# A change to a kernel

A Trainium2 kernel in raw Bass. Each change is traced through the code before it is run; then its result is given, and at the end why.

## The inputs

From the reference program:

~~~python
kernel_name = 'mk_vit_tower_cls_d1_tok_img768_r4_b27b77'
~~~

The reference program's inputs, by name, type and shape:

~~~text
x: float32 [64, 3, 224, 224]
cls_tok: float32 [1, 1, 192]
L0_tok_W_proj: float32 [192, 768]
L0_tok_b_proj: float32 [192]
L0_attn_wq: float32 [4, 192, 192]
L0_attn_wk: float32 [4, 192, 192]
L0_attn_wv: float32 [4, 192, 192]
L0_attn_wo: float32 [4, 192, 192]
L0_attn_w_gate: float32 [192, 768]
L0_attn_w_up: float32 [192, 768]
L0_ffn_gate_w: float32 [192, 4]
L0_ffn_gate_b: float32 [4]
L0_ffn_gate_center: float32 [4]
L0_ffn_w1: float32 [4, 192, 768]
L0_ffn_b1: float32 [4, 768]
L0_ffn_w2: float32 [4, 768, 192]
L0_ffn_b2: float32 [4, 192]
~~~

## The kernel

This version passes the check below. Parts that the changes do not touch are left out, as marked.

~~~python
from contextlib import ExitStack
import concourse.bass as bass
from concourse import mybir
F32 = mybir.dt.float32
F16 = mybir.dt.float16
ALU = mybir.AluOpType
ACT = mybir.ActivationFunctionType
AX_X = mybir.AxisListType.X
IMGS = 64
PAIR = 2
STEPS = IMGS // PAIR
TOK = 197
TP = PAIR * TOK
D = 192
KB = 96
DB = D // KB
PATCH = 768
PKT = PATCH // 128
E = 4
HD = 16
G = E * D // KB
HG = KB // HD
HU = HG // 2
HP = HG // 2
KS, QS = 3, 2
VW = 2 * HD + 1
WIN = 64
HID = 768
HM = HID // 128
ROWS = (128, TOK - 128)
QW = (0, 128)
KW0 = (0, TOK - 2 * 69)
KWN = (128, 138)
UNITS = G * 8
WSCALE = 256.0
INV = 1.0 / WSCALE
# ... lines 37 to 40 left out
def tile_of(tt):
    half, img = tt // 2, tt % 2
    return half, img, TOK * img + 128 * half, ROWS[half]
def unit_of(u):
    return u // 8, u // 4 % 2, u // 2 % 2, u % 2
def twos_of(g):
    return [(0, 3, 3 * (g // 3), g % 3)] if g < 6 else [(0, 2, 6, g - 6), (2, 1, g, 2)]
def vit_layer(nc, x_t, wp, tok_bias, wqkv, wo, wgu, gate_w, gate_bc, w1, b1, w2, b2, ident, mask_id,
              masks, out):
    with ExitStack() as ctx:
        def sb(name, shape, dt=F32):
            return ctx.enter_context(nc.sbuf_tensor(name, shape, dt))
        def sem(name):
            return ctx.enter_context(nc.semaphore(name))
        wp_s = sb("wp_s", [128, 2, PKT, D], F16)
        wqkv_s = sb("wqkv_s", [128, 2, 3, 2, E * D], F16)
        wgu_s = sb("wgu_s", [128, 2, 2 * E, 2 * D], F16)
        w1_s = sb("w1_s", [128, 2, 2, E, HID], F16)
        w2_s = sb("w2_s", [128, 2, E, HM, D], F16)
        gate_s = sb("gate_s", [128, 2, 2, E], F16)
        b2_s = sb("b2_s", [E, 2, D], F16)
        b1_s = sb("b1_s", [128, E, HM])
        tok_bias_s = sb("tok_bias_s", [128, 2, D])
# ... lines 64 to 68 left out
        x_s = sb("x_s", [128, 2, PKT, TP], F16)
        h_next = sb("h_next", [128, 4, D])
        h = sb("h", [128, 4, D])
        z = sb("z", [128, 4, 256])
        zt1 = sb("zt1", [128, 3, TP], F16)
        zt2 = sb("zt2", [128, 3, TP], F16)
# ... lines 75 to 84 left out
        ot = qt_f[:].rearrange("p (e c t) -> p e c t", e=E, c=4)
# ... lines 86 to 88 left out
        XR, PR = 4, 3
        p_s = sb("p_s", [128, XR * HU * KWN[1]])
        sig = p_s[:, 0:4 * D].rearrange("p (t d) -> p t d", t=4)
        gated = p_s[:, 4 * D:8 * D].rearrange("p (t d) -> p t d", t=4)
        smin = sb("smin", [128, XR, HU])
        pt = sb("pt", [128, PR, 2, HU * KWN[1]], F16)
# ... lines 95 to 102 left out
        GR = 3
        gel = sb("gel", [128, GR, TP])
        ht_f = sb("ht_f", [128, 2 * HM * TP], F16)
        ht = ht_f[:].rearrange("p (s m t) -> p s m t", s=2, m=HM)
        x_raw = ht_f[:].bitcast(F32).rearrange("p (k t) -> p k t", k=PKT)
        acc = sb("acc", [128, 4, D])
        bank = [ctx.enter_context(nc.psum_tensor(f"bank{n}", [128, 512], F32)) for n in range(8)]
        const_in = sem("const_in")
        stage_in = sem("stage_in")
        x_in = sem("x_in")
        y_out = sem("y_out")
# ... lines 114 to 120 stand in the diff
            x_hi x_lo""".split()
        S = {n: sem(n) for n in names}
        nums = sorted(s.num for s in S.values())
        assert nums == list(range(nums[0], nums[0] + len(nums)))
# ... lines 125 to 146 left out
        ]
        D_PASSES = ((0, 0, 0), (0, 0, 1), (1, 0, 0), (0, 1, 2), (1, 1, 2))
        def product(psum, passes):
# ... lines 150 to 160 stand in the diff
                if ready:
                    pe.wait_ge(S[ready], tt + 1)
                for blk in range(2):
                    mm = nc.tensor.transpose(bank[b0 + blk][:, c0:c0 + rows],
                                             z[0:rows, tt, 128 * blk:128 * blk + 128], ident_s[0:rows, 0:rows])
            mm.then_inc(S[done], 1)
        def high_of(act, b0, target, done, his):
            act.wait_ge(S[done], 1)
            for blk in range(2):
                nc.scalar.copy(target[:, 2 * blk, :], bank[b0 + blk][:, 0:TP]).then_inc(S[his], 1)
        def low_of(dve, b0, target, his, los):
            dve.wait_ge(S[his], 1)
            nc.vector.tensor_tensor(target[:, 1, :], bank[b0][:, 0:TP], target[:, 0, :],
                                    ALU.subtract).then_inc(S[los], 1)
            dve.wait_ge(S[his], 2)
            nc.vector.tensor_tensor(target[64:128, 2, :], bank[b0 + 1][64:128, 0:TP], target[64:128, 2, :],
                                    ALU.subtract).then_inc(S[los], 1)
        class Chain:
            def __init__(self, dve):
                self.dve, self.n = dve, 0
            def __call__(self, ins):
                self.n += 1
                ins.then_inc(S["dve_own"], 1)
                self.dve.wait_ge(S["dve_own"], self.n)
        def moments(chain, src, tt):
            half, img, _, rows = tile_of(tt)
            chain(nc.vector.bn_stats(stats[0:rows, tt, :], src[0:rows, tt, :]))
            chain(nc.vector.bn_aggr(mv[0:rows, tt, :], stats[0:rows, tt, :]))
            if img == 1:
                nc.vector.tensor_scalar(veps[0:rows, 2 * half:2 * half + 2], mv[0:rows, tt - 1:tt + 1, 1],
                                        LN_EPS, None, ALU.add).then_inc(S["var_ready"], 1)
        def inverse_std(pool, times):
            for half in range(2):
                t0, rows = 2 * half, ROWS[half]
                pool.wait_ge(S["var_ready"], 2 * times + half + 1)
                nc.gpsimd.tensor_tensor(rstd[0:rows, t0:t0 + 2], veps[0:rows, t0:t0 + 2],
                                        power[0:rows, t0:t0 + 2], ALU.pow).then_inc(S["rstd_ready"], 1)
        def normalise(dve, times, src, z, ready, tt):
            half, _, _, rows = tile_of(tt)
            dve.wait_ge(S["rstd_ready"], 2 * times + half + 1)
            for z0, z_n, s0 in ((0, D, 0), (D, 64, 128)):
                ins = nc.vector.tensor_scalar(z[0:rows, tt, z0:z0 + z_n], src[0:rows, tt, s0:s0 + z_n],
# ... lines 203 to 218 stand in the diff
                mm = product(bank[6][0:rows, E * tt:E * tt + E],
                             [(zt2[:, zi, c0:c0 + rows], gate_s[:, s, blk, :]) for s, blk, zi in D_PASSES])
            mm.then_inc(S["lg_mm"], 1)
        def choose(dve, chain):
            dve.wait_ge(S["lg_mm"], 1)
            for half in range(2):
                rows, t0 = ROWS[half], 2 * half
# ... lines 226 to 239 left out
                nc.vector.tensor_scalar(onehot_inv[0:rows, t0:t0 + 2, :], oh, INV, None,
                                        ALU.mult).then_inc(S["onehot_ready"], 1)
        def turn_onehot(pe):
# ... lines 243 to 247 left out
            mm.then_inc(S["oht_mm"], 1)
        def copy_onehot(dve):
            dve.wait_ge(S["oht_mm"], 1)
            nc.vector.tensor_copy(oht[:], bank[7][0:E, 0:TP]).then_inc(S["oht_ready"], 1)
        def bias2(pe):
            pe.wait_ge(S["oht_ready"], 1)
            for tt in range(4):
                half, img, c0, rows = tile_of(tt)
                mm = product(bank[6 + half][0:rows, D * img:D * img + D],
                             [(oht[:, c0:c0 + rows], b2_s[:, s, :]) for s in range(2)])
                if img == 1:
                    mm.then_inc(S["b2_mm"], 1)
        def add_bias2(dve):
# ... lines 261 to 310 stand in the diff
            for tt in range(4):
                half, img, _, rows = tile_of(tt)
                sp.wait_ge(S["acc_ready"], 2 + 4 * (E - 1) + tt + 1)
                sp.dma_start(out[pair, img, 128 * half:128 * half + rows, :],
                             acc[0:rows, tt, :]).then_inc(y_out, 16)
        with nc.Block() as block:
            @block.sync
            def _(sp):
                sp.dma_start(x_raw, x_t[0]).then_inc(x_in, 16)
                consts = [(ident_s, ident), (mask_id_s, mask_id), (masks_s, masks),
                          (tok_bias_s, tok_bias), (b1_s, b1)]
                sp.dma_start(gate_bc_s[:], gate_bc).then_inc(y_out, 16)
                sp.dma_start(wo_raw, wo).then_inc(const_in, 16)
                sp.dma_start(wgu_raw, wgu).then_inc(const_in, 16)
                for n, (stage, c0, cols, rows, src, _, _, free) in enumerate(splits):
                    if free:
                        sp.wait_ge(split_lo, free)
                    sp.dma_start(stage[0:rows, c0:c0 + cols], src).then_inc(stage_in, 16)
                    sp.wait_ge(stage_in, 16 * (n + 1))
                for dst, src in consts:
                    sp.dma_start(dst[:], src).then_inc(const_in, 16)
                sp.wait_ge(const_in, 16 * (2 + len(consts)))
            @block.scalar
            def _(act):
                for n, (stage, c0, cols, rows, _, target, scale, _) in enumerate(splits):
                    act.wait_ge(stage_in, 16 * (n + 1))
                    nc.scalar.activation(target(0), stage[0:rows, c0:c0 + cols], ACT.Copy,
                                         scale=scale).then_inc(split_hi, 1)
                for g in range(2 * E):
                    act.wait_ge(merge_mm, g + 1)
                    nc.scalar.activation(wgu_s[:, 0, g, :], bank[g][:, 0:2 * D], ACT.Copy,
                                         scale=WSCALE).then_inc(split_hi, 1)
                act.wait_ge(x_in, 16)
                nc.scalar.copy(x_s[:, 0], x_raw).then_inc(split_hi, 1)
            @block.vector
            def _(dve):
                for n, (stage, c0, cols, rows, _, target, scale, _) in enumerate(splits):
                    dve.wait_ge(split_hi, n + 1)
                    nc.vector.scalar_tensor_tensor(out=target(1), in0=stage[0:rows, c0:c0 + cols],
                                                   scalar=scale, in1=target(0), op0=ALU.mult,
                                                   op1=ALU.subtract).then_inc(split_lo, 1)
                for g in range(2 * E):
                    dve.wait_ge(split_hi, len(splits) + g + 1)
                    nc.vector.scalar_tensor_tensor(out=wgu_s[:, 1, g, :], in0=bank[g][:, 0:2 * D],
                                                   scalar=WSCALE, in1=wgu_s[:, 0, g, :], op0=ALU.mult,
                                                   op1=ALU.subtract).then_inc(split_lo, 1)
                dve.wait_ge(split_hi, len(splits) + 2 * E + 1)
                nc.vector.tensor_tensor(x_s[:, 1], x_raw, x_s[:, 0], ALU.subtract).then_inc(split_lo, 1)
                dve.wait_ge(split_lo, 4)
                nc.vector.memset(v[:, :, :, :, 2 * HD:VW], 1.0)
                nc.vector.memset(power[:], -0.5)
                for e in range(E):
                    nc.vector.memset(rank_s[:, e:e + 1], float(E - e))
            @block.tensor
            def _(pe):
                pe.wait_ge(const_in, 16 * 2)
                for g in range(2 * E):
                    e, i0 = g // 2, g % 2 * 128
                    for k in range(DB):
                        mm = nc.tensor.matmul(bank[g][:, 0:2 * D], wo_raw[:, k, e, i0:i0 + 128],
                                              wgu_raw[:, e * DB + k, :], start=(k == 0), stop=(k == DB - 1))
                    mm.then_inc(merge_mm, 1)
        with nc.Block() as block:
            @block.sync
            def _(sp):
# ... lines 376 to 383 stand in the diff
                high_of(act, 4, zt1, "z1t_mm", "z1t_hi")
            @block.gpsimd
            def _(pool):
                inverse_std(pool, 0)
# ... lines 388 to 403 stand in the diff
                return bank[n % PB][0:ROWS[j // 4], 0:2 * D]
            return bank[n % PB][0:KB, 0:TP]
        def proj_target(n, part):
            kind, j = proj[n]
            if kind == "v":
                half, img, _, rows = tile_of(j // 2)
                return v[0:rows, img, 2 * half, 24 * (j % 2):24 * (j % 2) + 24, part * HD:part * HD + HD]
            return (kt if kind == "k" else qt)[:, j, part, :]
        def proj_src(n):
            p = proj_psum(n)
            return p.rearrange("p (h d) -> p h d", d=HD) if proj[n][0] == "v" else p
        def proj_scale(n):
# ... lines 416 to 423 stand in the diff
        def split_heads(ap):
            return ap.rearrange("p (h k) -> p h k", h=HU)
        def shift_on_dve(u):
# ... lines 427 to 443 stand in the diff
            with nc.Block(no_gpsimd_drain=True) as block:
                @block.sync
                def _(sp):
                    def stack(g):
                        sp.wait_ge(S["proj_lo"], len(proj) if g >= 3 else 2 * 3)
# ... lines 449 to 471 left out
                def _(pe):
                    turn(pe, z, None, 6, "z2t_mm")
                    for n, (kind, j) in enumerate(proj):
# ... lines 475 to 481 left out
                        if n >= PB:
                            pe.wait_ge(S["proj_lo"], n - PB + 1)
                        if kind == "v":
                            _, _, c0, rows = tile_of(j // 2)
                            w0 = 2 * D * (j % 2)
                            passes = [(zt1[:, zi, c0:c0 + rows], wqkv_s[:, s, 2, blk, w0:w0 + 2 * D])
                                      for s, blk, zi in D_PASSES]
                        else:
                            m = 0 if kind == "q" else 1
                            passes = [(wqkv_s[:, s, m, blk, KB * j:KB * j + KB], zt1[:, zi, :])
                                      for s, blk, zi in D_PASSES]
                        product(proj_psum(n), passes).then_inc(S["proj_mm"], 1)
                    def scores(u):
                        g, half, hh, img = unit_of(u)
                        q0, rows = TOK * img + QW[half], ROWS[half]
                        k0, kn = TOK * img + KW0[half], KWN[half]
                        if u % 8 == 0:
# ... lines 499 to 504 stand in the diff
                                         start=True, stop=False)
                        for two, j0, j1 in ((0, 0, 2), (1, 2, 3)) if hh == 0 else ((1, 0, 1), (2, 1, 3)):
                            h0 = HU * hh
                            mm = nc.tensor.matmul(ps[:, j0 * kn:j1 * kn], qst[:, g % QS, two, q0:q0 + rows],
                                                  kst[:, g % KS, h0 + j0:h0 + j1, k0:k0 + kn],
                                                  start=False, stop=(j1 == HU))
                        mm.then_inc(S["scores_mm"], 1)
                    def turn_p(u):
                        _, half, _, _ = unit_of(u)
                        rows, kn, nk = ROWS[half], KWN[half], (128, 69)[half]
# ... lines 515 to 522 stand in the diff
                    def times_v(u):
                        g, half, hh, img = unit_of(u)
# ... lines 525 to 530 stand in the diff
                            pe.wait_ge(S["o_copied"], w)
                        for j in range(HU):
                            head = HG * g + HU * hh + j
                            passes = []
                            for b in range(1 + half):
                                c = ((1 + half) * j + b) * nk
                                passes += [(pt[0:nk, u % PR, s, c:c + rows], v[0:nk, img, half + b, head, :])
                                           for s in range(2)]
                            mm = product(o_bank(rows)[:, img, HU * hh + j, :], passes)
# ... lines 540 to 591 stand in the diff
                        nc.scalar.activation(proj_target(n, 0), proj_src(n), ACT.Copy,
                                             scale=proj_scale(n)).then_inc(S["proj_hi"], 1)
                        if n == PB:
                            act.wait_ge(x_in, 16 * i + 32)
                            nc.scalar.copy(x_s[:, 0], x_raw).then_inc(S["x_hi"], 1)
                    for s in range(PIPE):
                        w = window_at(s, LAG_OC)
                        if w is not None:
# ... lines 600 to 603 left out
                            nc.scalar.copy(o_raw[0:rows, w % 2], o_bank(rows)).then_inc(S["o_copied"], 1)
                        u = s - LAG_T
                        if 0 <= u < UNITS:
                            half = unit_of(u)[1]
                            nk, n = (128, 69)[half], HU * KWN[half]
# ... lines 609 to 615 stand in the diff
                            rows, kn = ROWS[half], KWN[half]
                            if shift_on_dve(s):
                                act.wait_ge(S["shifted"], 1 + sum(shift_on_dve(j) for j in range(s)))
                                ins = nc.scalar.activation(p_slot(s), p_slot(s), ACT.Exp, scale=-1.0)
                            else:
                                act.wait_ge(S["min_ready"], s + 1)
                                if s >= XR:
                                    act.wait_ge(S["pt_mm"], s - XR + 1)
                                for j in range(HU):
                                    ins = nc.scalar.activation(
# ... lines 626 to 647 stand in the diff
                        half, g = w % 2, w // 2
                        e, gp, rows = g // 2, g % 2, ROWS[half]
                        o = o_e[0:rows, e % 2, 2 * half:2 * half + 2]
# ... lines 651 to 654 left out
                        nc.gpsimd.tensor_tensor(mine, o_raw[0:rows, w % 2, :, :, 0:HD],
                                                o_raw[0:rows, w % 2, :, :, HD:2 * HD],
                                                ALU.add).then_inc(S["o_summed"], 1)
# ... lines 658 to 660 left out
                        if gp == 1:
                            twice = o[:, :, D:256].rearrange("p t (h d) -> p t h d", d=HD)
                            nc.gpsimd.tensor_tensor(twice, mine[:, :, 2:HG], rcp[:, :, 2:HG].broadcast_to(
                                [rows, PAIR, HG - 2, HD]), ALU.mult).then_inc(S["o_twice"], 1)
                            pool.wait_ge(S["o_twice"], 2 * e + half + 1)
                        nc.gpsimd.tensor_tensor(mine, mine, rcp.broadcast_to([rows, PAIR, HG, HD]),
# ... lines 667 to 679 stand in the diff
                    low_of(dve, 6, zt2, "z2t_hi", "z2t_lo")
                    for n in range(len(proj)):
                        dve.wait_ge(S["proj_hi"], n + 1)
                        nc.vector.scalar_tensor_tensor(out=proj_target(n, 1), in0=proj_src(n),
                                                       scalar=proj_scale(n), in1=proj_target(n, 0),
                                                       op0=ALU.mult, op1=ALU.subtract).then_inc(S["proj_lo"], 1)
                        if n == AT_CHOOSE:
                            choose(dve, chain)
# ... lines 688 to 693 stand in the diff
                        if s < UNITS:
                            half = unit_of(s)[1]
                            rows, kn = ROWS[half], KWN[half]
                            ps = split_heads(bank[s % 2][0:rows, 0:HU * kn])
# ... lines 698 to 700 left out
                            if shift_on_dve(s):
# ... lines 702 to 704 left out
                                nc.vector.tensor_tensor(split_heads(p_slot(s)), ps,
                                                        least.unsqueeze(2).broadcast_to([rows, HU, kn]),
                                                        ALU.subtract).then_inc(S["shifted"], 1)
                        u = s - LAG_T
                        if 0 <= u < UNITS:
# ... lines 710 to 716 stand in the diff
                        if w is not None:
                            rows = ROWS[w % 2]
                            dve.wait_ge(S["o_copied"], w + 1)
                            if w >= 2:
# ... lines 721 to 760 stand in the diff
            def _(sp):
                store(sp, STEPS - 1)
                sp.wait_ge(y_out, 64 * STEPS + 80)
            @block.tensor
            def _(pe):
                turn(pe, z, None, 6, "z2t_mm")
                pe.wait_ge(S["z2t_lo"], 2)
# ... lines 768 to 794 stand in the diff
    import numpy as np
    f = np.float32
    def rows(a, kb):
# ... lines 798 to 811 left out
        for two, n, j0, row in twos_of(g):
# ... lines 813 to 818 left out
    for half in range(2):
# ... lines 820 to 853 left out
~~~

## The check

Each version is built for the chip and then run in the instruction-level simulator with its race detector on. The run must end, and the outputs must be finite and agree with the reference within bounds. A version can fail by a data race, a semaphore race, a deadlock, NaN or inf, wrong values, a read of memory that it has not written, or a refusal by the build. The simulator fills memory that was never written with NaN and refuses most reads of bytes that still belong to an earlier tile.

## Change 1, to the kernel above

~~~diff
--- before.py
+++ after.py
@@ -114,7 +114,7 @@
         split_hi = sem("split_hi")
         split_lo = sem("split_lo")
         merge_mm = sem("merge_mm")
-        names = """patch_mm z1_ready z2_ready z1t_mm z1t_hi z1t_lo z2t_mm z2t_hi z2t_lo var_ready rstd_ready
+        names = """patch_mm embedded z1_ready z2_ready z1t_mm z1t_hi z1t_lo z2t_mm z2t_hi z2t_lo var_ready rstd_ready
             proj_mm proj_hi proj_lo v_dup stacked0 stacked1 stacked2 scores_mm min_ready shifted p_ready pt_mm pt_hi pt_lo pv_mm
             o_copied o_summed o_rcp_ready o_twice o_ready ot_mm ot_hi ot_lo gu_mm sig_ready dve_own h_moved
             lg_mm onehot_ready oht_mm oht_ready b2_mm acc_ready hid_mm gel_ready ht_hi ht_lo ffn_mm
@@ -150,11 +150,21 @@
             for n, (stat, mov) in enumerate(passes):
                 mm = nc.tensor.matmul(psum, stat, mov, start=(n == 0), stop=(n == len(passes) - 1))
             return mm
-        def patch_tile(tt):
+        PATCH_BANK, PATCH_PARTS = 2, 3
+        def patch_psum(tt):
+            return bank[PATCH_BANK][0:tile_of(tt)[3], D * (tt % 2):D * (tt % 2) + D]
+        def patch_part(pe, n):
+            tt, part = divmod(n, PATCH_PARTS)
             _, _, c0, rows = tile_of(tt)
-            product(bank[tt][0:rows, 0:D], [(x_s[:, s, k, c0:c0 + rows], wp_s[:, m, k, :])
-                                            for k in range(PKT) for s, m in ((0, 0), (0, 1), (1, 0))]
-                    ).then_inc(S["patch_mm"], 1)
+            if part == 0 and tt >= 2:
+                pe.wait_ge(S["embedded"], tt - 1)
+            passes = [(x_s[:, s, k, c0:c0 + rows], wp_s[:, m, k, :])
+                      for k in range(PKT) for s, m in ((0, 0), (0, 1), (1, 0))]
+            size = len(passes) // PATCH_PARTS
+            for p in range(size * part, size * part + size):
+                mm = nc.tensor.matmul(patch_psum(tt), *passes[p], start=(p == 0), stop=(p == len(passes) - 1))
+            if part == PATCH_PARTS - 1:
+                mm.then_inc(S["patch_mm"], 1)
         def turn(pe, z, ready, b0, done):
             for tt in range(4):
                 _, _, c0, rows = tile_of(tt)
@@ -203,16 +213,10 @@
                                               mv[0:rows, tt, 0:1], rstd[0:rows, tt:tt + 1], ALU.subtract,
                                               ALU.mult)
             ins.then_inc(S[ready], 1)
-        def embed(dve, chain):
-            for tt in range(4):
-                half, _, _, rows = tile_of(tt)
-                dve.wait_ge(S["patch_mm"], tt + 1)
-                chain(nc.vector.scalar_tensor_tensor(out=h_next[0:rows, tt, :], in0=bank[tt][0:rows, 0:D],
-                                                     scalar=INV, in1=tok_bias_s[0:rows, half, :],
-                                                     op0=ALU.mult, op1=ALU.add))
-                moments(chain, h_next, tt)
-            for tt in range(4):
-                normalise(dve, 0, h_next, z, "z1_ready", tt)
+        def add_token_bias(tt):
+            half, _, _, rows = tile_of(tt)
+            return nc.vector.scalar_tensor_tensor(out=h_next[0:rows, tt, :], in0=patch_psum(tt), scalar=INV,
+                                                  in1=tok_bias_s[0:rows, half, :], op0=ALU.mult, op1=ALU.add)
         def logits():
             for tt in range(4):
                 _, _, c0, rows = tile_of(tt)
@@ -261,50 +265,69 @@
             for half in range(2):
                 rows, t0 = ROWS[half], 2 * half
                 dve.wait_ge(S["b2_mm"], half + 1)
-                nc.vector.tensor_tensor(acc[0:rows, t0:t0 + 2, :], acc[0:rows, t0:t0 + 2, :],
+                nc.vector.tensor_tensor(acc[0:rows, t0:t0 + 2, :], h[0:rows, t0:t0 + 2, :],
                                         bank[6 + half][0:rows, 0:2 * D].rearrange("p (t d) -> p t d", t=2),
                                         ALU.add).then_inc(S["acc_ready"], 1)
-        def hidden_mm(pe, e):
-            for m in range(HM):
-                a = HM * e + m
-                if a >= 2:
-                    pe.wait_ge(S["gel_ready"], a - 1)
-                product(bank[5 + a % 2][:, 0:TP], [(w1_s[:, s, blk, e, 128 * m:128 * m + 128], zt2[:, zi, :])
-                                                   for s, blk, zi in D_PASSES]).then_inc(S["hid_mm"], 1)
-        def hidden_act(act, e):
-            for m in range(HM):
-                a = HM * e + m
-                act.wait_ge(S["hid_mm"], a + 1)
-                if a >= GR:
-                    act.wait_ge(S["ht_lo"], a - GR + 1)
-                nc.scalar.activation(gel[:, a % GR, :], bank[5 + a % 2][:, 0:TP], ACT.Gelu,
-                                     bias=b1_s[:, e, m:m + 1], scale=INV).then_inc(S["gel_ready"], 1)
-        def hidden_split(dve, e, in_loop):
-            for m in range(HM):
-                a = HM * e + m
-                dve.wait_ge(S["gel_ready"], a + 1)
-                if m == 0 and e == 0 and in_loop:
-                    dve.wait_ge(S["x_lo"], 1)
-                if m == 0 and e >= 1:
-                    dve.wait_ge(S["ffn_mm"], 4 * e)
-                nc.vector.tensor_copy(ht[:, 0, m, :], gel[:, a % GR, :]).then_inc(S["ht_hi"], 1)
-                dve.wait_ge(S["ht_hi"], a + 1)
-                nc.vector.tensor_tensor(ht[:, 1, m, :], gel[:, a % GR, :], ht[:, 0, m, :],
-                                        ALU.subtract).then_inc(S["ht_lo"], 1)
+        HID_BANK, OUT_BANK, EARLY = 6, 4, 2
+        def hidden_mm(pe, a):
+            e, m = divmod(a, HM)
+            if a >= 2:
+                pe.wait_ge(S["gel_ready"], a - 1)
+            product(bank[HID_BANK + a % 2][:, 0:TP],
+                    [(w1_s[:, s, blk, e, 128 * m:128 * m + 128], zt2[:, zi, :]) for s, blk, zi in D_PASSES]
+                    ).then_inc(S["hid_mm"], 1)
         def expert_mm(pe, b):
             e, tt = b // 4, b % 4
             _, _, c0, rows = tile_of(tt)
             pe.wait_ge(S["ht_lo"], HM * (e + 1))
-            pe.wait_ge(S["acc_ready"], 2 + b)
-            product(bank[7][0:rows, 0:D], [(ht[:, s, m, c0:c0 + rows], w2_s[:, w, e, m, :])
-                                           for m in range(HM) for s, w in ((0, 0), (0, 1), (1, 0))]
+            pe.wait_ge(S["acc_ready"], 2 + max(b - 1, 0))
+            product(bank[OUT_BANK + b % 2][0:rows, 0:D], [(ht[:, s, m, c0:c0 + rows], w2_s[:, w, e, m, :])
+                                                          for m in range(HM) for s, w in ((0, 0), (0, 1), (1, 0))]
                     ).then_inc(S["ffn_mm"], 1)
+        def experts_pe(pe):
+            for m in range(HM):
+                hidden_mm(pe, m)
+            for e in range(E):
+                if e + 1 < E:
+                    for m in range(EARLY):
+                        hidden_mm(pe, HM * (e + 1) + m)
+                for tt in range(4):
+                    expert_mm(pe, 4 * e + tt)
+                if e + 1 < E:
+                    for m in range(EARLY, HM):
+                        hidden_mm(pe, HM * (e + 1) + m)
+        def gelu(act, a):
+            e, m = divmod(a, HM)
+            act.wait_ge(S["hid_mm"], a + 1)
+            if a >= GR:
+                act.wait_ge(S["ht_lo"], a - GR + 1)
+            nc.scalar.activation(gel[:, a % GR, :], bank[HID_BANK + a % 2][:, 0:TP], ACT.Gelu,
+                                 bias=b1_s[:, e, m:m + 1], scale=INV).then_inc(S["gel_ready"], 1)
+        def hidden_high(act, a):
+            act.wait_ge(S["gel_ready"], a + 1)
+            nc.scalar.copy(ht[:, 0, a % HM, :], gel[:, a % GR, :]).then_inc(S["ht_hi"], 1)
+        def experts_act(act):
+            for e in range(E):
+                for m in range(EARLY):
+                    gelu(act, HM * e + m)
+                if e >= 1:
+                    act.wait_ge(S["ffn_mm"], 4 * e)
+                for m in range(EARLY):
+                    hidden_high(act, HM * e + m)
+                for m in range(EARLY, HM):
+                    gelu(act, HM * e + m)
+                    hidden_high(act, HM * e + m)
+        def hidden_low(pool, e):
+            for a in range(HM * e, HM * e + HM):
+                pool.wait_ge(S["ht_hi"], a + 1)
+                nc.gpsimd.tensor_tensor(ht[:, 1, a % HM, :], gel[:, a % GR, :], ht[:, 0, a % HM, :],
+                                        ALU.subtract).then_inc(S["ht_lo"], 1)
         def add_expert(dve, b):
             e, tt = b // 4, b % 4
             rows = tile_of(tt)[3]
             dve.wait_ge(S["ffn_mm"], b + 1)
             dve.wait_ge(S["acc_ready"], 2 + b)
-            nc.vector.scalar_tensor_tensor(out=acc[0:rows, tt, :], in0=bank[7][0:rows, 0:D],
+            nc.vector.scalar_tensor_tensor(out=acc[0:rows, tt, :], in0=bank[OUT_BANK + b % 2][0:rows, 0:D],
                                            scalar=onehot_inv[0:rows, tt, e:e + 1], in1=acc[0:rows, tt, :],
                                            op0=ALU.mult, op1=ALU.add).then_inc(S["acc_ready"], 1)
         def store(sp, pair):
@@ -376,8 +399,8 @@
                 sp.dma_start(x_raw, x_t[1]).then_inc(x_in, 16)
             @block.tensor
             def _(pe):
-                for tt in range(4):
-                    patch_tile(tt)
+                for n in range(4 * PATCH_PARTS):
+                    patch_part(pe, n)
                 turn(pe, z, "z1_ready", 4, "z1t_mm")
             @block.scalar
             def _(act):
@@ -388,16 +411,25 @@
             @block.vector
             def _(dve):
                 nc.vector.memset(kst, 0.0)
-                embed(dve, Chain(dve))
+                chain = Chain(dve)
+                for tt in range(4):
+                    dve.wait_ge(S["patch_mm"], tt + 1)
+                    add_token_bias(tt).then_inc(S["embedded"], 1)
+                    dve.wait_ge(S["embedded"], tt + 1)
+                    moments(chain, h_next, tt)
+                for tt in range(4):
+                    normalise(dve, 0, h_next, z, "z1_ready", tt)
                 low_of(dve, 4, zt1, "z1t_hi", "z1t_lo")
                 dve.wait_ge(S["z1t_mm"], 1)
                 nc.vector.memset(z[:], 0.0)
-                nc.vector.memset(acc[:], 0.0)
+                nc.vector.memset(h[:], 0.0)
         nc.all_engine_barrier(sems_to_clear=per_turn)
         qk = [(kind, j) for j in range(G) for kind in ("k", "q")]
         proj = qk[:6] + [("v", n) for n in range(8)] + qk[6:]
         v_first, PB = 6, 6
         AT_LOGITS, AT_CHOOSE, AT_ONEHOT, AT_BIAS2, AT_ADD2 = 4, 6, 12, 16, 19
+        def last_use(b):
+            return max(n for n in range(len(proj)) if n % PB == b) + 1
         def proj_psum(n):
             kind, j = proj[n]
             if kind == "v":
@@ -416,8 +448,10 @@
             return -INV * HD ** -0.5 if proj[n][0] == "q" else INV
         def stacks_done(g):
             return sum(16 * 9 * len(twos_of(n)) for n in range(g % 3, g + 1, 3))
+        T_BANK, O_BANK, OT_BANK = 3, 5, 6
+        GU_BANKS = (2, 0, 1, 3)
         def o_bank(rows):
-            return bank[4][0:rows, 0:PAIR * HG * VW].rearrange("p (i h c) -> p i h c", i=PAIR, h=HG)
+            return bank[O_BANK][0:rows, 0:PAIR * HG * VW].rearrange("p (i h c) -> p i h c", i=PAIR, h=HG)
         def p_slot(u):
             c0 = u % XR * HU * KWN[1]
             return p_s[0:ROWS[unit_of(u)[1]], c0:c0 + HU * KWN[unit_of(u)[1]]]
@@ -427,17 +461,15 @@
             return u % 4 in DVE_SHIFTS
         LAG_T, LAG_PV = 2, 3
         LAG_OC, LAG_OR = 4, 5
-        OT_STEP = 28
-        HID_STEP = 1
-        OUT_STEPS = (4, 7, 10, 13)
+        OT_STEP = 22
+        PATCH_STEP = 12
         PIPE = 16 * (E - 1) + OT_STEP + 1
         def window_at(s, lag):
             u = s - lag
             return u // 4 if 0 <= u < UNITS and u % 4 == 3 else None
-        def hidden_at(s):
-            return s // 16 if s < UNITS and s % 16 == HID_STEP else None
-        def output_at(s):
-            return 4 * (s // 16) + OUT_STEPS.index(s % 16) if 0 <= s < UNITS and s % 16 in OUT_STEPS else None
+        def patch_at(s):
+            n = s - PATCH_STEP
+            return n if 0 <= n < 4 * PATCH_PARTS else None
         def turned_at(s):
             return (s - OT_STEP) // 16 if s >= OT_STEP and (s - OT_STEP) % 16 == 0 else None
         with nc.Fori(0, STEPS) as i:
@@ -499,6 +531,8 @@
                             pe.wait_ge(S[f"stacked{g % 3}"], stacks_done(g))
                         if u >= 2:
                             pe.wait_ge(S["p_ready"], u - 1)
+                        else:
+                            pe.wait_ge(S["proj_lo"], last_use(u))
                         ps = bank[u % 2][0:rows, 0:HU * kn]
                         m0 = half * HU * KWN[0]
                         nc.tensor.matmul(ps, mask_id_s[0:rows, 0:rows], masks_s[0:rows, m0:m0 + HU * kn],
@@ -515,8 +549,10 @@
                         pe.wait_ge(S["p_ready"], u + 1)
                         if u >= 2:
                             pe.wait_ge(S["pt_lo"], u - 1)
+                        else:
+                            pe.wait_ge(S["proj_lo"], last_use(T_BANK + u))
                         for b in range(HU * kn // nk):
-                            mm = nc.tensor.transpose(bank[2 + u % 2][0:nk, b * nk:b * nk + rows],
+                            mm = nc.tensor.transpose(bank[T_BANK + u % 2][0:nk, b * nk:b * nk + rows],
                                                      p_slot(u)[:, b * nk:b * nk + nk],
                                                      ident_s[0:rows, 0:rows])
                         mm.then_inc(S["pt_mm"], 1)
@@ -525,6 +561,8 @@
                         w = u // 4
                         rows, nk = ROWS[half], (128, 69)[half]
                         pe.wait_ge(S["pt_lo"], u + 1)
+                        if u == 0:
+                            pe.wait_ge(S["proj_lo"], last_use(O_BANK))
                         if u == 4:
                             pe.wait_ge(S["v_dup"], 32)
                         if u % 4 == 0 and w >= 1:
@@ -540,52 +578,55 @@
                         mm.then_inc(S["pv_mm"], 1)
                     def turn_o(e):
                         pe.wait_ge(S["o_ready"], 4 * e + 4)
+                        if e == 0:
+                            pe.wait_ge(S["acc_ready"], 2)
+                        else:
+                            pe.wait_ge(S["ot_lo"], 2 * e)
                         for blk in range(2):
                             for tt in range(4):
                                 _, _, c0, rows = tile_of(tt)
-                                mm = nc.tensor.transpose(bank[5 + blk][:, c0:c0 + rows],
+                                mm = nc.tensor.transpose(bank[OT_BANK + blk][:, c0:c0 + rows],
                                                          o_e[0:rows, e % 2, tt, 128 * blk:128 * blk + 128],
                                                          ident_s[0:rows, 0:rows])
                             mm.then_inc(S["ot_mm"], 1)
-                    pe.wait_ge(S["proj_lo"], len(proj))
-                    pe.wait_ge(S["acc_ready"], 2)
+                    def gate_up(tt, experts):
+                        _, _, c0, rows = tile_of(tt)
+                        passes = [(ot[:, e, zi, c0:c0 + rows], wgu_s[:, s, 2 * e + blk, :])
+                                  for e in range(E) for s, blk, zi in D_PASSES]
+                        for n in range(len(D_PASSES) * experts[0], len(D_PASSES) * (experts[-1] + 1)):
+                            mm = nc.tensor.matmul(bank[GU_BANKS[tt]][0:rows, 0:2 * D], *passes[n],
+                                                  start=(n == 0), stop=(n == len(passes) - 1))
+                        return mm
                     for s in range(PIPE):
                         if s < UNITS:
                             scores(s)
+                        n = patch_at(s)
+                        if n is not None:
+                            if n == 0:
+                                pe.wait_ge(S["x_lo"], 1)
+                            patch_part(pe, n)
+                        tt = s - UNITS
+                        if 0 <= tt < 4:
+                            if tt == 0:
+                                pe.wait_ge(S["ot_lo"], 2 * (E - 1))
+                                pe.wait_ge(S["embedded"], 4)
+                            pe.wait_ge(S["pt_lo"] if tt == 3 else S["p_ready"], UNITS)
+                            gate_up(tt, range(0, E - 1))
                         if 0 <= s - LAG_T < UNITS:
                             turn_p(s - LAG_T)
                         if 0 <= s - LAG_PV < UNITS:
                             times_v(s - LAG_PV)
-                        e = hidden_at(s)
-                        if e is not None:
-                            if e >= 2:
-                                pe.wait_ge(S["ot_lo"], 2 * (e - 1))
-                            hidden_mm(pe, e)
-                        b = output_at(s)
-                        if b is not None:
-                            expert_mm(pe, b)
                         e = turned_at(s)
                         if e is not None:
-                            pe.wait_ge(S["gel_ready"], HM * min(e + 2, E))
-                            if e >= 1:
-                                pe.wait_ge(S["ot_lo"], 2 * e)
                             turn_o(e)
-                    pe.wait_ge(S["pt_lo"], UNITS)
-                    for tt in range(4):
-                        patch_tile(tt)
-                    pe.wait_ge(S["acc_ready"], 2 + 4 * E)
+                    turn(pe, z, "z1_ready", T_BANK + 1, "z1t_mm")
                     pe.wait_ge(S["ot_lo"], 2 * E)
                     for tt in range(4):
-                        _, _, c0, rows = tile_of(tt)
-                        product(bank[4 + tt][0:rows, 0:2 * D],
-                                [(ot[:, e, zi, c0:c0 + rows], wgu_s[:, s, 2 * e + blk, :])
-                                 for e in range(E) for s, blk, zi in D_PASSES]).then_inc(S["gu_mm"], 1)
-                        if tt == 2:
-                            turn(pe, z, "z1_ready", 0, "z1t_mm")
+                        gate_up(tt, range(E - 1, E)).then_inc(S["gu_mm"], 1)
+                    pe.wait_ge(S["z1t_lo"], 2)
+                    experts_pe(pe)
                 @block.scalar
                 def _(act):
-                    nc.scalar.copy(h[:, 0:2], h_next[:, 0:2])
-                    nc.scalar.copy(h[0:ROWS[1], 2:4], h_next[0:ROWS[1], 2:4]).then_inc(S["h_moved"], 1)
                     high_of(act, 6, zt2, "z2t_mm", "z2t_hi")
                     for n in range(len(proj)):
                         act.wait_ge(S["proj_mm"], n + 1)
@@ -609,7 +650,7 @@
                             act.wait_ge(S["pt_mm"], u + 1)
                             if u >= PR:
                                 act.wait_ge(S["pv_mm"], u - PR + 1)
-                            nc.scalar.copy(pt[0:nk, u % PR, 0, 0:n], bank[2 + u % 2][0:nk, 0:n]
+                            nc.scalar.copy(pt[0:nk, u % PR, 0, 0:n], bank[T_BANK + u % 2][0:nk, 0:n]
                                            ).then_inc(S["pt_hi"], 1)
                         if s < UNITS:
                             half = unit_of(s)[1]
@@ -626,22 +667,19 @@
                                         p_slot(s)[:, j * kn:j * kn + kn], bank[s % 2][0:rows, j * kn:j * kn + kn],
                                         ACT.Exp, scale=-1.0, bias=smin[0:rows, s % XR, j:j + 1])
                             ins.then_inc(S["p_ready"], 1)
-                        e = hidden_at(s)
-                        if e is not None:
-                            hidden_act(act, e)
                         e = turned_at(s)
                         if e is not None:
                             for blk in range(2):
                                 act.wait_ge(S["ot_mm"], 2 * e + blk + 1)
-                                nc.scalar.copy(ot[:, e, 2 * blk, :], bank[5 + blk][:, 0:TP]
+                                nc.scalar.copy(ot[:, e, 2 * blk, :], bank[OT_BANK + blk][:, 0:TP]
                                                ).then_inc(S["ot_hi"], 1)
+                    high_of(act, T_BANK + 1, zt1, "z1t_mm", "z1t_hi")
                     for tt in range(4):
                         rows = tile_of(tt)[3]
                         act.wait_ge(S["gu_mm"], tt + 1)
-                        nc.scalar.activation(sig[0:rows, tt, :], bank[4 + tt][0:rows, 0:D], ACT.Exp,
+                        nc.scalar.activation(sig[0:rows, tt, :], bank[GU_BANKS[tt]][0:rows, 0:D], ACT.Exp,
                                              scale=-INV).then_inc(S["sig_ready"], 1)
-                        if tt == 2:
-                            high_of(act, 0, zt1, "z1t_mm", "z1t_hi")
+                    experts_act(act)
                 @block.gpsimd
                 def _(pool):
                     def divide(w):
@@ -667,13 +705,18 @@
                                                 ALU.mult).then_inc(S["o_ready"], 1)
                     pool.wait_ge(S["x_hi"], 1)
                     nc.gpsimd.tensor_tensor(x_s[:, 1], x_raw, x_s[:, 0], ALU.subtract).then_inc(S["x_lo"], 1)
-                    for g in range(G):
-                        if g >= 1:
-                            divide(2 * g - 1)
-                        divide(2 * g)
+                    pool.wait_ge(S["acc_ready"], 2)
+                    nc.gpsimd.tensor_copy(h[:, 0:2], h_next[:, 0:2])
+                    nc.gpsimd.tensor_copy(h[0:ROWS[1], 2:4], h_next[0:ROWS[1], 2:4]).then_inc(S["h_moved"], 1)
+                    for w in range(2 * G - 2):
+                        divide(w)
+                    inverse_std(pool, 0)
+                    divide(2 * G - 2)
                     divide(2 * G - 1)
-                    inverse_std(pool, 0)
+                    hidden_low(pool, 0)
                     inverse_std(pool, 1)
+                    for e in range(1, E):
+                        hidden_low(pool, e)
                 @block.vector
                 def _(dve):
                     chain = Chain(dve)
@@ -688,6 +731,7 @@
                         if n == AT_ONEHOT + 1:
                             copy_onehot(dve)
                         if n == AT_ADD2:
+                            dve.wait_ge(y_out, 64 * i + 16)
                             add_bias2(dve)
                     shifts = 0
                     for s in range(PIPE):
@@ -710,7 +754,7 @@
                             half = unit_of(u)[1]
                             nk, n = (128, 69)[half], HU * KWN[half]
                             dve.wait_ge(S["pt_hi"], u + 1)
-                            nc.vector.tensor_tensor(pt[0:nk, u % PR, 1, 0:n], bank[2 + u % 2][0:nk, 0:n],
+                            nc.vector.tensor_tensor(pt[0:nk, u % PR, 1, 0:n], bank[T_BANK + u % 2][0:nk, 0:n],
                                                     pt[0:nk, u % PR, 0, 0:n], ALU.subtract
                                                     ).then_inc(S["pt_lo"], 1)
                         w = window_at(s, LAG_OR)
@@ -721,40 +765,45 @@
                                 dve.wait_ge(S["o_ready"], w - 1)
                             nc.vector.reciprocal(o_rcp[0:rows, w % 2], o_raw[0:rows, w % 2, :, :, 2 * HD:VW]
                                                  ).then_inc(S["o_rcp_ready"], 1)
-                        e = hidden_at(s)
-                        if e is not None:
-                            hidden_split(dve, e, True)
-                        b = output_at(s - 1)
-                        if b is not None:
-                            add_expert(dve, b)
+                        n = patch_at(s - 1)
+                        if n is not None and n % PATCH_PARTS == PATCH_PARTS - 1:
+                            if n == PATCH_PARTS - 1:
+                                dve.wait_ge(S["h_moved"], 1)
+                            dve.wait_ge(S["patch_mm"], n // PATCH_PARTS + 1)
+                            add_token_bias(n // PATCH_PARTS).then_inc(S["embedded"], 1)
+                        if s == UNITS:
+                            dve.wait_ge(S["embedded"], 4)
+                            for tt in range(4):
+                                moments(chain, h_next, tt)
+                        if s == UNITS + 2:
+                            for tt in range(4):
+                                normalise(dve, 0, h_next, z, "z1_ready", tt)
                         e = turned_at(s)
                         if e is not None:
                             dve.wait_ge(S["ot_hi"], 2 * e + 1)
-                            nc.vector.tensor_tensor(ot[:, e, 1, :], bank[5][:, 0:TP], ot[:, e, 0, :],
+                            nc.vector.tensor_tensor(ot[:, e, 1, :], bank[OT_BANK][:, 0:TP], ot[:, e, 0, :],
                                                     ALU.subtract).then_inc(S["ot_lo"], 1)
                             dve.wait_ge(S["ot_hi"], 2 * e + 2)
-                            nc.vector.tensor_tensor(ot[64:128, e, 2, :], bank[6][64:128, 0:TP],
+                            nc.vector.tensor_tensor(ot[64:128, e, 2, :], bank[OT_BANK + 1][64:128, 0:TP],
                                                     ot[64:128, e, 2, :], ALU.subtract).then_inc(S["ot_lo"], 1)
-                    embed(dve, chain)
-                    dve.wait_ge(S["h_moved"], 1)
-                    dve.wait_ge(y_out, 64 * i + 80)
+                    low_of(dve, T_BANK + 1, zt1, "z1t_hi", "z1t_lo")
                     for tt in range(4):
                         rows = tile_of(tt)[3]
-                        sg, gu = sig[0:rows, tt, :], gated[0:rows, tt, :]
+                        sg, gu, gu_psum = sig[0:rows, tt, :], gated[0:rows, tt, :], bank[GU_BANKS[tt]]
                         dve.wait_ge(S["sig_ready"], tt + 1)
                         chain(nc.vector.tensor_scalar(sg, sg, 1.0, None, ALU.add))
                         chain(nc.vector.reciprocal(sg, sg))
-                        chain(nc.vector.scalar_tensor_tensor(out=gu, in0=bank[4 + tt][0:rows, 0:D], scalar=INV,
+                        chain(nc.vector.scalar_tensor_tensor(out=gu, in0=gu_psum[0:rows, 0:D], scalar=INV,
                                                              in1=sg, op0=ALU.mult, op1=ALU.mult))
-                        chain(nc.vector.scalar_tensor_tensor(out=gu, in0=bank[4 + tt][0:rows, D:2 * D],
+                        chain(nc.vector.scalar_tensor_tensor(out=gu, in0=gu_psum[0:rows, D:2 * D],
                                                              scalar=INV, in1=gu, op0=ALU.mult, op1=ALU.mult))
-                        chain(nc.vector.tensor_tensor(acc[0:rows, tt, :], h[0:rows, tt, :], gu, ALU.add))
-                        moments(chain, acc, tt)
-                        if tt == 2:
-                            low_of(dve, 0, zt1, "z1t_hi", "z1t_lo")
-                    dve.wait_ge(S["z1t_mm"], 1)
-                    for tt in range(4):
-                        normalise(dve, 1, acc, z, "z2_ready", tt)
+                        chain(nc.vector.tensor_tensor(h[0:rows, tt, :], h[0:rows, tt, :], gu, ALU.add))
+                        moments(chain, h, tt)
+                    for b in range(4 * E):
+                        add_expert(dve, b)
+                        if b == 3:
+                            for tt in range(4):
+                                normalise(dve, 1, h, z, "z2_ready", tt)
             nc.all_engine_barrier(sems_to_clear=per_turn)
         with nc.Block() as block:
             @block.sync
@@ -768,27 +817,24 @@
                 logits()
                 turn_onehot(pe)
                 bias2(pe)
-                for e in range(E):
-                    if e == 0:
-                        pe.wait_ge(S["acc_ready"], 2)
-                    hidden_mm(pe, e)
-                    for tt in range(4):
-                        expert_mm(pe, 4 * e + tt)
+                pe.wait_ge(S["acc_ready"], 2)
+                experts_pe(pe)
             @block.scalar
             def _(act):
                 high_of(act, 6, zt2, "z2t_mm", "z2t_hi")
+                experts_act(act)
+            @block.gpsimd
+            def _(pool):
                 for e in range(E):
-                    hidden_act(act, e)
+                    hidden_low(pool, e)
             @block.vector
             def _(dve):
                 low_of(dve, 6, zt2, "z2t_hi", "z2t_lo")
                 choose(dve, Chain(dve))
                 copy_onehot(dve)
                 add_bias2(dve)
-                for e in range(E):
-                    hidden_split(dve, e, False)
-                    for tt in range(4):
-                        add_expert(dve, 4 * e + tt)
+                for b in range(4 * E):
+                    add_expert(dve, b)
 def layouts(x, cls_tok, L0_tok_W_proj, L0_tok_b_proj, L0_attn_wq, L0_attn_wk, L0_attn_wv, L0_attn_wo,
             L0_attn_w_gate, L0_attn_w_up, L0_ffn_gate_w, L0_ffn_gate_b, L0_ffn_gate_center, L0_ffn_w1,
             L0_ffn_b1, L0_ffn_w2, L0_ffn_b2):
~~~

### Trace

1. The hunks, in order.
   - Names: `embedded` is added.
   - `patch_part`/`patch_psum` replace `patch_tile`: the patch product moves from `bank[tt]` to bank 2, columns 0–191 for even tt and 192–383 for odd, 3 parts of 6 matmuls each.
   - `add_token_bias` replaces `embed`.
   - `add_bias2` reads `h` instead of `acc`; hidden banks become 6/7, output banks 4/5; the ht high copy moves to ACT and the ht low to Pool.
   - Prologue: patch parts, `embedded` increments, memset of `h` instead of `acc`.
   - Banks in the loop: scores 0/1, patch 2, transposes 3/4, O 5, OT 6/7, gate/up (2, 0, 1, 3). `last_use` waits replace `proj_lo >= len(proj)`.
   - Loop: patch at steps 12–23, gate_up at 64–67, experts at the end; the `h` move goes to Pool; the `y_out` wait becomes `64*i + 16` at AT_ADD2.
   - Epilogue: the same expert routines, with Pool doing the low part.

2. Projection banks. `proj` has 16 + 8 = 24 entries and PB = 6, so the last uses are n = 18..23 for banks 0..5. `scores(0)` waits proj_lo 19 and `scores(1)` 20; `turn_p(0)` waits 22, `turn_p(1)` 23; `times_v(0)` waits 24. Bank 2 needs 21, and PE reaches its first patch part at s = 12, after `times_v(0)` at s = 3. These handoffs are closed by `last_use`.

3. Gate/up: tt = 0 at s = 64 waits ot_lo 6, embedded 4 and p_ready 64. The turn of e = 2 is at 22 + 32 = 54, patch part 11 at s = 23. tt = 3 at s = 67 waits pt_lo 64, after the last `turn_p` at s = 65. Could PE wait for ever? ACT's unit 63 and DVE's unit 63 belong to step 63 and need nothing later from PE. The accumulation groups left open sit in banks 2, 0, 1, 3. The later z1 turn uses 4 and 5, and the OT turn 6 and 7, so no `start` clears a partial sum.

4. Pool order: divides 0–13, `inverse_std(0)`, divides 14 and 15. The statistics come from DVE at s = 64. DVE's reciprocal for w = 14 (s = 64) needs o_ready 13, for w = 15 (s = 68) 14; divides 0–13 supply 14 without the statistics. There is no cycle here.

5. Experts. HM = 6. Hidden unit a uses bank 6 + a%2 and waits gel_ready a−1. Output b uses bank 4 + b%2 and waits acc_ready 2 + b − 1, which is the add of b−2. For e = 1, ACT issues gelu 6 and 7, then waits ffn_mm 4 before overwriting ht; Pool's low part waits ht_hi. gelu a waits ht_lo a−2, so the third gel slot is free. PE's early pair precedes its four outputs, so the ffn_mm wait can be met. The GpSimd operands (`gel`, `ht`, `h`, `h_next`) are all SBUF, so its lack of PSUM access is respected.

6. `h`: Pool waits acc_ready 2 before overwriting it, after `add_bias2` has read it. DVE's first in-loop token bias waits h_moved 1 before overwriting `h_next`. That new data path is ordered.

7. Patch in one bank. The old code gave each tt a bank of its own. Now `bank[PATCH_BANK][0:tile_of(tt)[3], D * (tt % 2):...]` puts tt = 0 and tt = 1 in bank 2. Does PE write the bank while DVE reads it? The only PE wait is `if part == 0 and tt >= 2: pe.wait_ge(S["embedded"], tt - 1)`.
   - Prologue, n = 0..2: tt = 0 writes partitions 0–127, columns 0–191; the last matmul raises patch_mm to 1.
   - n = 3: tt = 1, part 0, has no wait. PE begins 18 matmuls into columns 192–383 on the same partitions at once.
   - DVE passes `dve.wait_ge(S["patch_mm"], 1)` and runs `add_token_bias(0)`, reading columns 0–191 of bank 2.

   Disjoint columns do not help: the Trainium skill's PSUM page states that a TensorE write and a VectorE read in the same bank and 32-partition quadrant at the same time collide, whatever the address, and that the hardware does not arbitrate; guards must go by bank and quadrant. Nothing orders tt = 1's matmuls with that read.

8. The later tiles. tt = 2 (n = 6) waits embedded 1, so tt = 0's read is done, but tt = 1's read of bank 2 starts at patch_mm 2 while PE may already write tt = 2. The byte overlap is guarded, the bank is not. tt = 3 against tt = 2's read has the same gap. tt = 1's `start` clears the bank's written bits, but tt = 0's group has finished, so the accumulated values are not lost that way.

9. The same pair in the loop: n = 2 at s = 14 finishes tt = 0, n = 3 is issued at s = 15 directly after `scores(15)`. DVE reads tt = 0 in its step s = 15, after it has processed scores(15). PE's write and DVE's read are thus unordered and near each other in every iteration.

10. Removed wait on `acc`. The old loop ended with `dve.wait_ge(y_out, 64 * i + 80)`, so iteration i's own store had left `acc` before the epilogue. The new wait, `64 * i + 16`, covers only the stores of earlier iterations (16 from `gate_bc`, 64 each). In iteration i it is right. In the epilogue, `add_bias2(dve)` writes `acc` with no y_out wait, while the DMAs reading `acc` that iteration 31 issued may still run. Part of the in-loop sync code is left out, so a wait there cannot be excluded; on the printed lines this is a second unordered pair, met much later.

11. Weighing. The slots, semaphore counts and expert pipeline close, and no cycle or unwritten read turned up. The bank 2 overlap in the prologue comes first: patch tile 1 is written while tile 0 is read, with no wait between them. The unguarded `acc` in the epilogue is of the same class and ranks second. The forecast is a reported PSUM bank conflict; the remaining doubt is whether the race detector judges by bank or only by bytes.

Verdict before the run: it fails with a data race (chance of passing: 13 in 100).

### Result

The version failed with a data race.

~~~text
PsumBankConflict: PSUM bank conflict (core 0): DVE READ(bank2) and the earlier PE WRITE(bank2) both use PSUM bank 2, partitions 0-31, and nothing orders them: the earlier instruction is PE instruction #52 and engine DVE is only synchronized with PE instructions through #34.
Prior Instruction I-230 :  PE Matmult out=[dt.float32@bank2_set+192:[[512, 128], [1, 192]]] in=[dt.float16@wp_s_set+960:[[2304, 128], [1, 192]], dt.float16@x_s_set+4531:[[4728, 128], [1, 128]]] start_tensor_calc=False stop_tensor_calc=True tile_size=(128, 128) tile_position=(0, 0)  update:S[patch_mm]++1
Current Instruction I-296 : DVE TensorScalarPtr wait:S[patch_mm]>=1 out=[dt.float32@h_next_set:[[768, 128], [1, 192]]] in=[dt.float32@bank2_set:[[512, 128], [1, 192]], 0.00390625, dt.float32@tok_bias_s_set:[[384, 128], [1, 192]]] op0=AluOpType.mult reverse0=False op1=AluOpType.add reverse1=False apply_transpose=False is_tensor_scalar_addr=False is_scalar_tensor_tensor=True is_tensor_tensor_scan=False negate_second_output=False  update:S[embedded]++1
~~~

## Trying a fix

Steps 7 to 9 found it: `patch_mm>=1` (I-296) leaves tile 1's final matmul, I-230 (PE #52), unordered; DVE knows PE through #34. Each tile needs its predecessor's `embedded`; in the loop that wait must follow `turn_p`, or it deadlocks. Step 10's epilogue `acc` wait is mended too.

~~~diff
--- before.py
+++ after.py
@@ -157,6 +157,6 @@
             tt, part = divmod(n, PATCH_PARTS)
             _, _, c0, rows = tile_of(tt)
-            if part == 0 and tt >= 2:
-                pe.wait_ge(S["embedded"], tt - 1)
+            if part == 0 and tt >= 1:
+                pe.wait_ge(S["embedded"], tt)
             passes = [(x_s[:, s, k, c0:c0 + rows], wp_s[:, m, k, :])
                       for k in range(PKT) for s, m in ((0, 0), (0, 1), (1, 0))]
@@ -601,9 +601,4 @@
                         if s < UNITS:
                             scores(s)
-                        n = patch_at(s)
-                        if n is not None:
-                            if n == 0:
-                                pe.wait_ge(S["x_lo"], 1)
-                            patch_part(pe, n)
                         tt = s - UNITS
                         if 0 <= tt < 4:
@@ -617,4 +612,9 @@
                         if 0 <= s - LAG_PV < UNITS:
                             times_v(s - LAG_PV)
+                        n = patch_at(s)
+                        if n is not None:
+                            if n == 0:
+                                pe.wait_ge(S["x_lo"], 1)
+                            patch_part(pe, n)
                         e = turned_at(s)
                         if e is not None:
@@ -833,4 +833,5 @@
                 choose(dve, Chain(dve))
                 copy_onehot(dve)
+                dve.wait_ge(y_out, 64 * STEPS + 16)
                 add_bias2(dve)
                 for b in range(4 * E):
~~~

Each patch tile now starts after DVE has read its predecessor. The new risk is a cycle: at steps 15, 18 and 21 DVE needs `pt_hi` before its token bias, and PE now issues `turn_p` before waiting. The epilogue wait, 64 * 32 + 16, matches the loop's stores. Left-out lines, such as the input reload sharing bytes with `ht`, could still hide a second fault, yet the printed orderings close, so a pass is likelier. Chance of passing: 77 in 100.

The patched version failed with a data race.

~~~text
RaceCondition: Single-core race (core 0)
WRITE(qt_f) without proper synchronization with prior op READ(qt_f) that updates stacked2 to 208, but this WRITE only waited on stacked2 >= 144. The prior op is SDMA packets on HWDGE queue of SP (qSPDynamicHW) engines 0,1,2,3,4,5,6,7,8,9,10,11,12,13,14,15 (#67 on engine 0).
Prior Instruction I-455 :  SP DMACopy out=[dt.float16@stacks_f_set+310866:[[9456, 32], [394, 3], [1, 394]]] in=[dt.float16@qt_f_set+405820:[[6304, 32], [788, 3], [1, 394]]] queue=qSPDynamicHW mode=Copy oob_is_err=True cce_op=AluOpType.bypass single_packet=False ant_dge_precooked=False  update:S[stacked2]+=16
Current Instruction I-3098 : ACT TensorCopy wait:S[ot_mm]>=4 out=[dt.float16@qt_f_set+2364:[[6304, 128], [1, 394]]] in=[dt.float32@bank7_set:[[512, 128], [1, 394]]]  update:S[ot_hi]++1
~~~

### A second try, on top of the first

The bank 2 conflict is gone; a race it hid now shows. I-3098, ACT's copy into `ot` at offset 2364, is expert 1's (`ot_mm` >= 4), and `ot` lies over `qt_f`. I-455, an SP stack DMA, reads that place, group 3, and raises `stacked2` to 208. Group 2 gave 9 * 16 = 144; 208 therefore belongs to group 5, whose `stacks_done` is 288. PE waits for 288 only in `scores(40)`. The change set `OT_STEP = 22`, so expert 1 turns at 22 + 16 = 38, before it; 28 gave 44. With 24 the turns fall at 24, 40, 56 and 72. Each follows the stack wait of its group range in PE order. An extra wait at 38 would rest on SP's left-out wait; the step number does not.

~~~diff
--- before.py
+++ after.py
@@ -462,5 +462,5 @@
         LAG_T, LAG_PV = 2, 3
         LAG_OC, LAG_OR = 4, 5
-        OT_STEP = 22
+        OT_STEP = 24
         PATCH_STEP = 12
         PIPE = 16 * (E - 1) + OT_STEP + 1
~~~

At step 40 `scores(40)` takes `stacked2` to 288 before `turn_o(1)`, and ACT copies only after `ot_mm`. Expert 2 at 56 still precedes `gate_up` at 64, and 72 lies within `PIPE` = 73. The `o_ready` counts 4, 8, 12 and 16 are available four steps earlier. New cycle risk is small; another fault behind this one, in the expert tail or the epilogue, weighs more. Chance of passing: 80 in 100.

The patched version passed the check.

The last run passed with the three mended orderings together; the epilogue `y_out` wait was never tested alone, and the patched version was not run on a chip. The patch cures both reported faults. It gives up PE's next tile beside DVE's read, and two of the six steps by which turns moved earlier. A 288 wait before `turn_o(1)` is another place. "the printed orderings close" was false: expert 1's turn preceded `scores(40)`.

## Why change 1 failed

The rule for the first fault is that of the skill's PSUM page: accesses by two engines must be guarded by bank and quadrant, not by address. Before the change `bank[tt]` gave every tile its own bank.

A chip would be harmed when the accesses overlap: the page says the hardware does not arbitrate, raises `PSUM_COLLISION`, and colliding reads mostly return wrong data. This version on a chip: not run.

The second fault falls under another rule: bytes that a DMA reads may be overwritten by a compute instruction only if that is ordered after the DMA's completion, and the skill's DMA page names the full count as the sign that all data has landed. An intermediate count covers earlier transfers at most. Before the change the later turn stood behind the group's stack wait in PE order, so no wait of its own was needed.

The trace in hindsight. The forecast was right. Step 7 decided it, with the exact pair and missing wait of the message; step 8 extends it to the later tiles.

Step 9 is right that the loop has the fault, but it names the wrong write. Part n = 3 at s = 15 comes before `turn_p(13)` in PE order, and DVE waits for `pt_hi` 14, which follows that transpose, before its token bias of step 15. The write of n = 3 is therefore ordered before the read. The unordered writes start with n = 4 at s = 16, where `scores(16)` waits, besides `stacked2`, only for `p_ready` 15, from step 14. The same chain through `turn_p` is why the first try had to place its wait after it.

Step 3 is false in "ACT's unit 63 and DVE's unit 63 belong to step 63": that holds for the exponentials, but the `pt_hi` and `pt_lo` of unit 63, which `pt_lo` 64 needs, come at step 63 + LAG_T = 65. Its conclusion stands, since `turn_p(63)` at s = 65 precedes the wait at s = 67.

Step 11's doubt is settled: the detector judges by bank and partitions. Its "The slots, semaphore counts and expert pipeline close" went too far. No step follows `OT_STEP` from 28 to 22 against the bytes that `ot` shares with `qt_f`, and the first try's run reported a race there.

Step 10 rested partly on left-out lines. The patched version adds `dve.wait_ge(y_out, 64 * STEPS + 16)` before the last `add_bias2`, but no run reported that pair, so whether it would be reported without the wait: not run.

To carry over. When a change packs matmul outputs that had separate PSUM banks into different columns of one bank, check that every access by another engine is ordered against all PE writes to that bank and quadrant, not only those to the same columns. When it also moves a step earlier, list the waits that the step used to follow, and check the readers of every buffer whose bytes it overwrites.
